# A change to a kernel

A Trainium2 kernel in raw Bass. Each change is traced through the code before it is run; then its result is given, and at the end why.

## The inputs

From the reference program:

~~~python
kernel_name = 'mk_early_fusion_d4_tok_img768_r4_f5456f'
~~~

The reference program's inputs, by name, type and shape:

~~~text
x: float32 [16, 1, 256, 256]
txt: float32 [16, 128, 192]
L0_tok_w: float32 [192, 1024]
L0_tok_b: float32 [192]
L0_attn_Wq: float32 [192, 192]
L0_attn_Wk: float32 [192, 192]
L0_attn_Wv: float32 [192, 192]
L0_ffn_router_w: float32 [8, 192]
L0_ffn_Wg: float32 [8, 768, 192]
L0_ffn_Wu: float32 [8, 768, 192]
L0_ffn_Wd: float32 [8, 192, 768]
L1_attn_Wqkv: float32 [576, 192]
L1_attn_Wproj: float32 [192, 192]
L1_attn_bproj: float32 [192]
L1_attn_s_q: float32 []
L1_attn_s_k: float32 []
L1_attn_s_v: float32 []
L1_attn_s_attn: float32 []
L1_attn_s_after: float32 []
L1_ffn_Wr: float32 [16, 192]
L1_ffn_W1: float32 [16, 192, 768]
L1_ffn_b1: float32 [16, 768]
L1_ffn_W2: float32 [16, 768, 192]
L1_ffn_b2: float32 [16, 192]
L2_attn_W_qkv: float32 [192, 576]
L2_attn_W_proj: float32 [192, 192]
L2_attn_b_proj: float32 [192]
L2_attn_gamma: float32 [192]
L2_attn_beta: float32 [192]
L2_attn_random_features: float32 [64, 16]
L2_ffn_weights_in: float32 [21, 192]
L2_ffn_weights_out: float32 [21, 192]
L3_attn_w_qkv: float32 [576, 192]
L3_attn_w_proj: float32 [192, 192]
L3_attn_b_proj: float32 [192]
L3_ffn_phi: float32 [64, 16, 192]
L3_ffn_ln_g: float32 [64, 192]
L3_ffn_ln_b: float32 [64, 192]
L3_ffn_w1: float32 [64, 192, 384]
L3_ffn_b1: float32 [64, 384]
L3_ffn_w2: float32 [64, 384, 192]
L3_ffn_b2: float32 [64, 192]
~~~

## The kernel

This version passes the check below. Parts that the changes do not touch are left out, as marked.

~~~python
from contextlib import ExitStack
import numpy as np
import concourse.bass as bass
from concourse import mybir
F32 = mybir.dt.float32
BF16 = mybir.dt.bfloat16
I32 = mybir.dt.int32
U32 = mybir.dt.uint32
ALU = mybir.AluOpType
ACT = mybir.ActivationFunctionType
AXX = mybir.AxisListType.X
B, N, D = 16, 192, 192
H2 = 96
TILES = 2 * B
T = B * N
LANES = 2
TURNS = B // LANES
HEADS, DH = 12, 16
GROUPS = 3
ROUND = 12582912.0
EPS = 1e-5
def ds(start, size):
    return bass.ds(start, size)
class Core:
    def __init__(self, nc, ctx):
# ... lines 26 to 31 stand in the diff
        return (ctx or self.ctx).enter_context(self.nc.sbuf_tensor(name, shape, dt))
    def ps(self, name, shape, ctx, dt=F32):
        return ctx.enter_context(self.nc.psum_tensor(name, shape, dt))
    def sem(self, name):
        s = self.nc.alloc_semaphore(name=name)
        self.sems.append(s)
        return s
# ... lines 39 to 45 left out
def embed(k, patchesT, tok_wT, tok_b, txt, visits):
    nc, h = k.nc, k.h
    PF, PT = 1024, 64
    FC = PF // 128
    with ExitStack() as ctx:
        pat = [k.sb(f"pat{u}", [128, FC, 128], ctx=ctx) for u in range(LANES)]
        w = k.sb("tok_w", [128, FC, D], ctx=ctx)
        bias = k.sb("tok_bias", [1, D], ctx=ctx)
# ... lines 54 to 56 left out
        pat_in, w_in, txt_in = [k.sem(f"pat_in{u}") for u in range(LANES)], k.sem("tokw_in"), k.sem("txt_in")
        consts, embedded, stored = k.sem("tok_consts"), k.sem("embedded"), k.sem("emb_stored")
        turns = B // 2 // LANES
        src = patchesT.rearrange("(c p) t -> p c t", p=128)
        block = ctx.enter_context(nc.Block())
        @block.sync
        def _(sp):
            sp.dma_start(w[:], tok_wT.rearrange("(c p) n -> p c n", p=128)).then_inc(w_in, 16)
            sp.dma_start(bias[:], tok_b).then_inc(w_in, 16)
            with sp.Fori(0, turns) as i:
                for u in range(LANES):
                    sp.wait_ge(embedded, i * LANES + u + 1)
                    sp.dma_start(pat[u][:], src[:, :, ds((i * LANES + u) * 128, 128)]).then_inc(pat_in[u], 16)
# ... lines 70 to 89 left out
        def _(pe):
            pe.wait_ge(w_in, 32)
            pe.wait_ge(consts, 3)
            with pe.Fori(0, turns) as i:
                for u in range(LANES):
                    pe.wait_ge(pat_in[u], i * 16 + 16)
                    pe.wait_ge(stored, i * LANES + u + 1)
                    pe.matmul(acc[u][:, 0:D], ones[:], bias[:], start=True, stop=False)
# ... lines 98 to 101 left out
        def _(dve):
            nc.vector.memset(k.rstd[:, 0:1], 0.0).then_inc(stored, LANES)
            nc.vector.memset(k.rstd[:, 1:2], 0.0).then_inc(embedded, LANES)
            with dve.Fori(0, turns) as i:
                for u in range(LANES):
                    dve.wait_ge(embedded, LANES + i * LANES + u + 1)
# ... lines 108 to 157 stand in the diff
            last = pe.transpose(out[:, dh * N + th * H2:dh * N + th * H2 + H2],
                                rows[:, th, dh * H2:dh * H2 + H2], k.ident[0:H2, 0:H2])
    return last
def split2(x):
    return x.rearrange("p (a n) -> p a n", a=2)
def attention0(k, WqT, WkT, WvT):
    nc, h = k.nc, k.h
    with ExitStack() as ctx:
# ... lines 166 to 168 left out
        rows, xT, qT, kT, v = (lanes(x, [H2, 2, D]) for x in ("rows", "xT", "qT", "kT", "v"))
# ... lines 170 to 172 left out
        S = {x: k.sem(f"a0_{x}") for x in (
# ... lines 174 to 179 left out
        def _(sp):
            for w, src in ((wq, WqT), (wk, WkT), (wv, WvT)):
                sp.dma_start(w[:], halves(src)).then_inc(S["w_in"], 16)
        @block.tensor
        def _(pe):
            pe.wait_ge(S["w_in"], 48)
            with pe.Fori(0, TURNS) as i:
# ... lines 187 to 221 left out
        def _(act):
            with act.Fori(0, TURNS) as i:
# ... lines 224 to 230 left out
                for u in range(LANES):
                    act.wait_ge(S["nmax"], i * LANES + u + 1)
                    for t in range(2):
                        last = nc.scalar.activation(prob[u][:, t, :], view(u, 0)[:, t, :], ACT.Exp,
                                                    bias=nmax[u][:, t:t + 1], accum_out=psum_[u][:, t:t + 1])
                    last.then_inc(S["prob"], 1)
        @block.vector
        def _(dve):
            with dve.Fori(0, TURNS) as i:
# ... lines 240 to 244 left out
                for u in range(LANES):
                    dve.wait_ge(S["scores"], i * LANES + u + 1)
                    nc.vector.tensor_reduce(nmax[u][:], view(u, 0), AXX, ALU.max, negate=True).then_inc(S["nmax"], 1)
                for u in range(LANES):
                    dve.wait_ge(S["probs_turned"], i * LANES + u + 1)
                    nc.vector.tensor_copy(probT[u][:], view(u, 1)).then_inc(S["probT"], 1)
                    nc.vector.tensor_scalar(den[u][:], psum_[u][:], float(D) ** 0.5, None, ALU.mult).then_inc(S["den"], 1)
                    dve.wait_ge(S["den"], i * LANES + u + 1)
                    nc.vector.reciprocal(rden[u][:], den[u][:]).then_inc(S["rden"], 1)
# ... lines 254 to 262 left out
FC = FF // 128
# ... lines 264 to 266 left out
def norm_and_score(k, name, routerT, logits, E, keep):
    nc, h = k.nc, k.h
    with ExitStack() as ctx:
        w = k.sb(f"{name}_router", [H2, 2, E], ctx=ctx)
        rows = [k.sb(f"{name}_rows{u}", [H2, 2, D], ctx=ctx) for u in range(LANES)]
# ... lines 272 to 274 left out
        w_in, rowed, turned, copied, kept, scored, logged = (
            k.sem(f"{name}_{x}") for x in ("w_in", "rowed", "turned", "copied", "kept", "scored", "logged"))
# ... lines 277 to 281 left out
        def _(dve):
            nc.vector.memset(rows[0][:, 0, 0:1], 0.0).then_inc(kept, LANES)
            with dve.Fori(0, TURNS) as i:
                for u in range(LANES):
                    dve.wait_ge(kept, i * LANES + u + 1)
                    normed_rows(k, rows[u], i, u).then_inc(rowed, 1)
                    if keep:
                        dve.wait_ge(rowed, i * LANES + u + 1)
                        hb = h[:, ds((i * LANES + u) * 2, 2), :]
# ... lines 291 to 296 left out
        def _(pool):
            with pool.Fori(0, TURNS) as i:
                for u in range(LANES):
                    pool.wait_ge(rowed, i * LANES + u + 1)
                    nc.gpsimd.tensor_copy(k.cent[:, ds((i * LANES + u) * 2, 2), :], rows[u][:]).then_inc(kept, 1)
# ... lines 302 to 321 left out
def route(k, name, logits, gate, wts, place_of, expert_of, E, probs_first):
# ... lines 323 to 325 left out
    with ExitStack() as ctx:
# ... lines 327 to 343 left out
        before = k.ps(f"{name}_before", [128, 512], ctx)
        total = k.ps(f"{name}_total", [128, 512], ctx)
        step, counted, to_exp, exped, masked, summed = (
            k.sem(f"{name}_{x}") for x in ("step", "counted", "to_exp", "exped", "masked", "summed"))
# ... lines 348 to 375 left out
        def _(dve):
# ... lines 377 to 381 left out
            def running_sum(a, b, n, axis):
                d = 1
                while d < n:
                    at = (lambda x, lo, hi: x[:, lo:hi]) if axis == 1 else None
# ... lines 386 to 448 left out
def add_expert_biases(k, name, gate, b2, E):
    nc, h = k.nc, k.h
    with ExitStack() as ctx:
        w = k.sb(f"{name}_b2", [E, D], ctx=ctx)
        rows = [k.sb(f"{name}_g{u}", [H2, 2, E], ctx=ctx) for u in range(LANES)]
# ... lines 454 to 456 left out
        w_in, rowed, turned, copied, summed = (k.sem(f"{name}_g{x}") for x in ("w_in", "rowed", "turned", "copied", "summed"))
# ... lines 458 to 462 left out
        def _(dve):
            with dve.Fori(0, TURNS) as i:
                for u in range(LANES):
                    nc.vector.tensor_copy(rows[u][:], gate[:, ds((i * LANES + u) * 2, 2), :]).then_inc(rowed, 1)
                for u in range(LANES):
                    dve.wait_ge(summed, i * LANES + u + 1)
                    hb = h[:, ds((i * LANES + u) * 2, 2), :]
# ... lines 470 to 491 left out
def send(k, name, visits, place_of):
    nc = k.nc
    with ExitStack() as ctx:
# ... lines 495 to 497 left out
        def _(pool):
            for t in range(TILES):
                for r in range(2):
                    pool.indirect_dma_start(out=visits, out_offset=bass.IndirectOffsetOnAxis(ap=place_of[:, r, t:t + 1], axis=0),
                                            in_=k.cent[:, t, :], in_offset=None).then_inc(sent, 16)
            pool.wait_ge(sent, 16 * 2 * TILES)
def experts(k, name, visits, answers, expert_of, E, w_in1, w_in2, w_down, b1):
# ... lines 505 to 508 left out
    with ExitStack() as ctx:
# ... lines 510 to 513 left out
        bias = None if gated else two("b1_", [128, FC])
        rows, xT = two("vrows", [128, RC, D]), two("vxT", [H2, 2, ROWS])
# ... lines 516 to 520 left out
        loaded = [k.sem(f"{name}_loaded{r}") for r in range(2)]
        rowed = [k.sem(f"{name}_vrowed{r}") for r in range(2)]
        stored = [k.sem(f"{name}_vstored{r}") for r in range(2)]
        turned, copied, lifted, gates, hidden, lowered, outed = (
            k.sem(f"{name}_v{x}") for x in ("turned", "copied", "lifted", "gates", "hidden", "lowered", "outed"))
# ... lines 526 to 528 left out
        def _(sp):
            with sp.Fori(0, NT // 2) as i:
                for r in range(2):
# ... lines 532 to 538 left out
                    else:
                        sp.dma_start(bias[r][:], b1[ds(e, 1)].rearrange("o p c -> p (o c)")).then_inc(loaded[r], 16)
# ... lines 541 to 572 left out
        def _(act):
            with act.Fori(0, NT // 2) as i:
# ... lines 575 to 577 left out
                for r in range(2):
                    n = i * 2 + r
                    for j in range(FC):
# ... lines 581 to 584 left out
                        else:
                            nc.scalar.activation(hid[r][:, j, :], pg[j % 3][:, 0:ROWS], ACT.Gelu,
                                                 bias=bias[r][:, j:j + 1]).then_inc(hidden, 1)
# ... lines 588 to 594 left out
        def _(dve):
            for at, (of, ahead) in enumerate(((stored[0], 16), (stored[1], 16), (lowered, 2), (outed, 2), (hidden, 3))):
                nc.vector.memset(out[0][:, 0, at:at + 1], 0.0).then_inc(of, ahead)
            with dve.Fori(0, NT // 2) as i:
                for r in range(2):
                    n = i * 2 + r
                    if gated:
                        for j in range(FC):
                            dve.wait_ge(gates, n * FC + j + 1)
                            nc.vector.tensor_tensor(hid[r][:, j, :], silu[j % 2][:], pg[j % 3][:, ROWS:2 * ROWS],
                                                    ALU.mult).then_inc(hidden, 1)
# ... lines 606 to 610 left out
def collect(k, name, answers, wts, place_of, parts=4):
    nc, h = k.nc, k.h
    with ExitStack() as ctx:
        got = [k.sb(f"{name}_got{r}", [H2, TILES, D], ctx=ctx) for r in range(2)]
        come = [k.sem(f"{name}_come{p}") for p in range(parts)]
        scaled, added = k.sem(f"{name}_scaled"), k.sem(f"{name}_added")
# ... lines 617 to 626 left out
        def _(dve):
            for p in range(parts):
                at = slice(p * n, p * n + n)
                dve.wait_ge(come[p], 32 * n)
                for r in range(2):
                    nc.vector.tensor_tensor(got[r][:, at, :], got[r][:, at, :],
                                            wts[r][:, at].unsqueeze(2).broadcast_to([H2, n, D]), ALU.mult).then_inc(scaled, 1)
                for r in range(2):
                    dve.wait_ge(scaled, 2 * p + r + 1)
# ... lines 636 to 657 left out
HR = HEADS // ROUNDS
# ... lines 659 to 663 left out
        for which in range(2):
# ... lines 665 to 679 left out
def attention1(k, wqk_src, wv_src, wproj_src, bias_src, steps_src):
    nc, h = k.nc, k.h
    LO, HI, TOP = -4.0, 3.0, 7.0
    with ExitStack() as ctx:
# ... lines 684 to 686 left out
        bias = k.sb("a1_bias", [H2, D], ctx=ctx)
# ... lines 688 to 692 left out
        rows, xT = lanes("rows", [H2, 2, D]), lanes("xT", [H2, 2, D])
# ... lines 694 to 698 left out
        at = lanes("at", [H2, HR, 2 * N], BF16)
# ... lines 700 to 702 left out
        S = {x: k.sem(f"a1_{x}") for x in (
            "loaded", "consts", "biased", "rows", "turned", "xT", "qkv", "scaled", "clipped", "qkv_ready", "scores",
# ... lines 705 to 707 left out
        def both(u, j):
            return split2(bank[u][0:H2, j, 0:2 * D])
        @block.sync
        def _(sp):
            sp.dma_start(wqk[:], halves(wqk_src)).then_inc(S["loaded"], 16)
            sp.dma_start(wv[:], halves(wv_src)).then_inc(S["loaded"], 16)
            sp.dma_start(wp[:], halves(wproj_src)).then_inc(S["loaded"], 16)
            sp.dma_start(bias[:], bias_src.broadcast_to([H2, D])).then_inc(S["loaded"], 16)
            sp.dma_start(s[:], steps_src.broadcast_to([128, 5])).then_inc(S["loaded"], 16)
# ... lines 717 to 724 stand in the diff
            with pe.Fori(0, TURNS) as i:
                for u in range(LANES):
                    pe.wait_ge(S["rows"], i * LANES + u + 1)
                    turn(pe, k, bank[u][0:H2, 3, :], rows[u]).then_inc(S["turned"], 1)
                for u in range(LANES):
                    pe.wait_ge(S["xT"], i * LANES + u + 1)
                    project_padded(pe, bank[u], xT[u], wqk, wv).then_inc(S["qkv"], 1)
                for r in range(ROUNDS):
# ... lines 733 to 742 left out
                    for u in range(LANES):
                        pe.wait_ge(S["at_ready"], (i * ROUNDS + r) * LANES + u + 1)
                        for n in range(HR):
                            c = (r * HR + n) * DH
                            for t in range(2):
                                for m in range(2):
                                    last = pe.matmul(bank[u][0:H2, 3, t * D + c:t * D + c + DH],
                                                     at[u][:, n, m * N + t * H2:m * N + t * H2 + H2],
# ... lines 751 to 756 left out
                for u in range(LANES):
                    pe.wait_ge(S["oT"], i * LANES + u + 1)
                    times_turned(pe, both(u, 1), oT[u], wp).then_inc(S["projected"], 1)
        @block.scalar
        def _(act):
            act.wait_ge(S["consts"], 2)
            with act.Fori(0, TURNS) as i:
                for u in range(LANES):
                    act.wait_ge(S["turned"], i * LANES + u + 1)
                    nc.scalar.activation(xT[u][:], both(u, 3), ACT.Copy).then_inc(S["xT"], 1)
                for u in range(LANES):
# ... lines 768 to 771 left out
                    nc.scalar.activation(v_s[u][:], both(u, 3), ACT.Identity, scale=inv[0:H2, 2:3]).then_inc(S["scaled"], 1)
# ... lines 773 to 777 left out
                for u in range(LANES):
                    act.wait_ge(S["out"], i * LANES + u + 1)
                    nc.scalar.activation(o_s[u][:], both(u, 3), ACT.Identity, scale=fac[0:H2, 3:4]).then_inc(S["o_scaled"], 1)
                for u in range(LANES):
                    act.wait_ge(S["o_turned"], i * LANES + u + 1)
                    nc.scalar.activation(oT[u][:], both(u, 0), ACT.Copy).then_inc(S["oT"], 1)
        @block.vector
        def _(dve):
            def rounded(out, x):
                return nc.vector.tensor_scalar(out, x, ROUND, ROUND, ALU.add, ALU.subtract)
            dve.wait_ge(S["loaded"], 80)
            nc.vector.reciprocal(inv[:], s[:]).then_inc(S["consts"], 1)
            nc.vector.tensor_scalar(fac[:, 0:1], s[:, 0:1], s[:, 1:2], DH ** -0.5 / N, ALU.mult, ALU.mult)
            nc.vector.tensor_scalar(fac[:, 2:3], s[:, 3:4], s[:, 2:3], None, ALU.mult).then_inc(S["clipped"], LANES)
            dve.wait_ge(S["consts"], 1)
            dve.wait_ge(S["clipped"], LANES)
            nc.vector.tensor_scalar(fac[:, 1:2], fac[:, 0:1], inv[:, 3:4], None, ALU.mult)
            nc.vector.tensor_scalar(fac[:, 3:4], fac[:, 2:3], inv[:, 4:5], None, ALU.mult).then_inc(S["consts"], 1)
            with dve.Fori(0, TURNS) as i:
                for u in range(LANES):
                    normed_rows(k, rows[u], i, u).then_inc(S["rows"], 1)
                for u in range(LANES):
                    dve.wait_ge(S["scaled"], i * LANES + u + 1)
# ... lines 801 to 806 left out
                for r in range(ROUNDS):
                    for u in range(LANES):
# ... lines 809 to 812 left out
                        nc.vector.tensor_scalar(at[u][:], at_c[u][:], ROUND, None, ALU.subtract).then_inc(S["at_ready"], 1)
                for u in range(LANES):
                    dve.wait_ge(S["o_scaled"], i * LANES + u + 1)
                    nc.vector.tensor_scalar(o_c[u][:], o_s[u][:], LO, HI, ALU.max, ALU.min).then_inc(S["o_clipped"], 1)
                for u in range(LANES):
                    dve.wait_ge(S["o_clipped"], i * LANES + u + 1)
# ... lines 819 to 825 stand in the diff
VA = DH + 1
def attention3(k, wqk_src, wv_src, wproj_src, bias_src):
    nc, h = k.nc, k.h
    SCALE = DH ** -0.5
    with ExitStack() as ctx:
        wqk = k.sb("a3_wqk", [H2, 2, 2 * PAD], ctx=ctx)
        wv = k.sb("a3_wv", [H2, 2, D], ctx=ctx)
        wp = k.sb("a3_wp", [H2, 2, D], ctx=ctx)
        bias = k.sb("a3_bias", [H2, D], ctx=ctx)
        def lanes(name, shape, dt=F32):
            return [k.sb(f"a3_{name}{u}", shape, dt, ctx=ctx) for u in range(LANES)]
        rows, xT = lanes("rows", [H2, 2, D]), lanes("xT", [H2, 2, D])
# ... lines 838 to 843 left out
        S = {x: k.sem(f"a3_{x}") for x in (
            "loaded", "biased", "ones", "rows", "turned", "xT", "qkv", "qkv_copied", "scores", "top", "below",
            "prob", "p_turned", "probT", "out", "rden", "o", "o_turned", "oT", "projected")}
        block = ctx.enter_context(nc.Block())
        def both(u, j):
# ... lines 849 to 854 left out
        def _(sp):
            sp.dma_start(wqk[:], halves(wqk_src)).then_inc(S["loaded"], 16)
            sp.dma_start(wv[:], halves(wv_src)).then_inc(S["loaded"], 16)
            sp.dma_start(wp[:], halves(wproj_src)).then_inc(S["loaded"], 16)
            sp.dma_start(bias[:], bias_src.broadcast_to([H2, D])).then_inc(S["loaded"], 16)
        @block.gpsimd
        def _(pool):
# ... lines 862 to 869 stand in the diff
            with pe.Fori(0, TURNS) as i:
                for u in range(LANES):
                    pe.wait_ge(S["rows"], i * LANES + u + 1)
                    turn(pe, k, bank[u][0:H2, 3, :], rows[u]).then_inc(S["turned"], 1)
                for u in range(LANES):
# ... lines 875 to 905 left out
                for u in range(LANES):
                    pe.wait_ge(S["oT"], i * LANES + u + 1)
                    times_turned(pe, both(u, 1), oT[u], wp).then_inc(S["projected"], 1)
        @block.scalar
        def _(act):
            act.wait_ge(S["ones"], LANES)
            with act.Fori(0, TURNS) as i:
                for u in range(LANES):
                    act.wait_ge(S["turned"], i * LANES + u + 1)
                    nc.scalar.activation(xT[u][:], both(u, 3), ACT.Copy).then_inc(S["xT"], 1)
                for u in range(LANES):
# ... lines 917 to 919 left out
                    nc.scalar.activation(v[u][:, :, :, 0:DH], both(u, 3).rearrange("p t (h e) -> p t h e", h=HEADS),
# ... lines 921 to 928 left out
                for u in range(LANES):
                    act.wait_ge(S["o_turned"], i * LANES + u + 1)
                    nc.scalar.activation(oT[u][:], both(u, 0), ACT.Copy).then_inc(S["oT"], 1)
        @block.vector
        def _(dve):
            with dve.Fori(0, TURNS) as i:
                for u in range(LANES):
                    normed_rows(k, rows[u], i, u).then_inc(S["rows"], 1)
                for r in range(ROUNDS):
                    for u in range(LANES):
# ... lines 939 to 941 left out
                        nc.vector.tensor_reduce(top[u][:], s4, AXX, ALU.max).then_inc(S["top"], 1)
                        dve.wait_ge(S["top"], n + 1)
                        nc.vector.tensor_tensor(below[u][:].rearrange("p n (t m) -> p n t m", t=2), s4,
                                                top[u][:].unsqueeze(3).broadcast_to([H2, HR, 2, N]),
                                                ALU.subtract).then_inc(S["below"], 1)
                for u in range(LANES):
                    dve.wait_ge(S["out"], i * LANES + u + 1)
                    nc.vector.reciprocal(rden[u][:], sums(u)[:, :, :, DH]).then_inc(S["rden"], 1)
                    dve.wait_ge(S["rden"], i * LANES + u + 1)
                    nc.vector.tensor_tensor(o[u][:].rearrange("p t (h e) -> p t h e", h=HEADS),
                                            sums(u)[:, :, :, 0:DH],
                                            rden[u][:].unsqueeze(3).broadcast_to([H2, 2, HEADS, DH]),
# ... lines 954 to 960 stand in the diff
HALF_HEADS = HEADS // 2
PAIRS = HEADS // 2
def attention2(k, wqkv_src, feat_src, wproj_src, bias_src):
    nc, cent = k.nc, k.cent
    EPS_N = 1e-6 * FEATURES
    with ExitStack() as ctx:
        w = k.sb("a2_w", [H2, 2, 3 * D], ctx=ctx)
        wp = k.sb("a2_wp", [H2, 2, D], ctx=ctx)
        bias = k.sb("a2_bias", [H2, D], ctx=ctx)
# ... lines 970 to 973 left out
        rows, xT, qT, kT, q2, k2 = (lanes(x, [H2, 2, D]) for x in ("rows", "xT", "qT", "kT", "q2", "k2"))
# ... lines 975 to 981 left out
        S = {x: k.sem(f"a2_{x}") for x in (
# ... lines 983 to 985 left out
        def both(u, j):
# ... lines 987 to 990 left out
        def _(sp):
            sp.dma_start(w[:], halves(wqkv_src)).then_inc(S["loaded"], 16)
            sp.dma_start(wp[:], halves(wproj_src)).then_inc(S["loaded"], 16)
            sp.dma_start(bias[:], bias_src.broadcast_to([H2, D])).then_inc(S["loaded"], 16)
# ... lines 995 to 1002 left out
        def _(pe):
            pe.wait_ge(S["loaded"], 80)
            with pe.Fori(0, TURNS) as i:
# ... lines 1006 to 1008 left out
                for u in range(LANES):
# ... lines 1010 to 1016 left out
                    times_turned(pe, both(u, 2), xT[u], w[:, :, 2 * D:3 * D]).then_inc(S["qkv"], 1)
# ... lines 1018 to 1053 left out
                for u in range(LANES):
                    pe.wait_ge(S["oT"], i * LANES + u + 1)
                    times_turned(pe, both(u, 3), oT[u], wp).then_inc(S["projected"], 1)
        @block.scalar
        def _(act):
            act.wait_ge(S["preset"], 2 * LANES)
            with act.Fori(0, TURNS) as i:
                for u in range(LANES):
                    act.wait_ge(S["turned"], i * LANES + u + 1)
                    nc.scalar.activation(xT[u][:], both(u, 0), ACT.Copy).then_inc(S["xT"], 1)
                for u in range(LANES):
# ... lines 1065 to 1069 left out
                    nc.scalar.activation(v[u][:, :, :, 0:DH], both(u, 2).rearrange("p t (h e) -> p t h e", h=HEADS),
# ... lines 1071 to 1079 left out
                for u in range(LANES):
                    act.wait_ge(S["o_turned"], i * LANES + u + 1)
                    nc.scalar.activation(oT[u][:], both(u, 2), ACT.Copy).then_inc(S["oT"], 1)
        @block.vector
        def _(dve):
            dve.wait_ge(S["preset"], 2 * LANES)
            with dve.Fori(0, TURNS) as i:
                for u in range(LANES):
                    normed_rows(k, rows[u], i, u).then_inc(S["rows"], 1)
                for u in range(LANES):
                    dve.wait_ge(S["kv_sums"], i * LANES + u + 1)
                    src = bank[u][:, 0, 0:PAIRS * 2 * VA].rearrange("p (a e) -> p a e", a=PAIRS)
                    nc.vector.tensor_copy(kv[u][0:64, :, 0:VA], src[0:64, :, 0:VA])
                    nc.vector.tensor_copy(kv[u][64:128, :, VA:2 * VA], src[64:128, :, VA:2 * VA]).then_inc(S["kv"], 1)
                for u in range(LANES):
# ... lines 1095 to 1097 left out
                    nc.vector.reciprocal(rden[u][:], den[u][:]).then_inc(S["rden"], 1)
                    dve.wait_ge(S["rden"], i * LANES + u + 1)
                    nc.vector.tensor_tensor(o[u][:].rearrange("p t (h e) -> p t h e", h=HEADS),
                                            sums(u)[:, :, :, 0:DH],
                                            rden[u][:].unsqueeze(3).broadcast_to([H2, 2, HEADS, DH]),
                                            ALU.mult).then_inc(S["o"], 1)
                for u in range(LANES):
                    dve.wait_ge(S["projected"], i * LANES + u + 1)
                    nc.vector.tensor_tensor(y[u][:], both(u, 3), rows[u][:], ALU.add).then_inc(S["y"], 1)
                    dve.wait_ge(S["y"], i * LANES + u + 1)
                    nc.vector.tensor_tensor(cent[:, ds((i * LANES + u) * 2, 2), :], y[u][:],
                                            bias[:].unsqueeze(1).broadcast_to([H2, 2, D]), ALU.add)
def add_normed(k, gamma_src, beta_src, parts=4):
    nc, h, cent = k.nc, k.h, k.cent
    with ExitStack() as ctx:
# ... lines 1113 to 1119 stand in the diff
        def _(sp):
            sp.dma_start(gamma[:], gamma_src.broadcast_to([H2, D])).then_inc(loaded, 16)
            sp.dma_start(beta[:], beta_src.broadcast_to([H2, D])).then_inc(loaded, 16)
        @block.gpsimd
        def _(pool):
            pool.wait_ge(loaded, 32)
            for p in range(parts):
                at = slice(p * n, p * n + n)
                nc.gpsimd.tensor_tensor(h[:, at, :], h[:, at, :], beta[:].unsqueeze(1).broadcast_to([H2, n, D]),
                                        ALU.add).then_inc(moved, 1)
# ... lines 1130 to 1147 stand in the diff
DEPTH = 11
def walk_tree(k, logits, coeff):
    nc = k.nc
    LAST = NODES - 1
    with ExitStack() as ctx:
        def big(x, n=NODES):
            return k.sb(f"tree_{x}", [H2, TILES, n], ctx=ctx)
        seen, right, act, got = big("seen"), big("right"), big("gelu"), big("got")
        a, b = big("a", 1), big("b", 1)
        step, gelued = k.sem("tree_step"), k.sem("tree_gelued")
# ... lines 1158 to 1162 left out
        def _(dve):
            done = [0]
            def link(ins):
                done[0] += 1
                ins.then_inc(step, 1)
                dve.wait_ge(step, done[0])
# ... lines 1169 to 1174 left out
            while first <= LAST:
                end = min(2 * first + 1, NODES)
                here = slice(first, end)
                link(tt(got[:, :, here], seen[:, :, here], act[:, :, here], ALU.mult))
                whole = min(end, (NODES - 1) // 2)
                if whole > first:
                    up = slice(first, whole)
                    lo, hi = 2 * first + 1, 2 * whole + 1
                    for x, out in ((seen, seen), (got, coeff)):
                        link(tt(out[:, :, lo + 1:hi:2], x[:, :, up], right[:, :, up], ALU.mult))
                        link(tt(out[:, :, lo:hi:2], x[:, :, up], out[:, :, lo + 1:hi:2], ALU.subtract))
                if end > max(whole, first):
                    up = slice(max(whole, first), end)
                    if 2 * first + 1 <= LAST:
                        link(nc.vector.tensor_reduce(a[:], seen[:, :, up], AXX, ALU.add))
# ... lines 1190 to 1204 left out
SLOTS = EXPERTS3 * PER
# ... lines 1206 to 1208 left out
QC = QS // 128
# ... lines 1210 to 1212 left out
def slots_prepare(k, phiT, xnT, xr, phi, token_row):
    nc = k.nc
    EPS_PHI = 1e-6
    with ExitStack() as ctx:
        sq = k.sb("sp_sq", [H2, 2, SLOTS], ctx=ctx)
        norm, root, scale = (k.sb(f"sp_{x}", [H2, 2, PER], ctx=ctx) for x in ("norm", "root", "scale"))
        rows = [k.sb(f"sp_rows{u}", [H2, 2, D], ctx=ctx) for u in range(LANES)]
# ... lines 1220 to 1222 left out
        S = {x: k.sem(f"sp_{x}") for x in ("loaded", "squared", "normed", "step", "rooted", "scaled", "ones", "rows",
# ... lines 1224 to 1230 left out
        def _(act):
            act.wait_ge(S["loaded"], 16)
            nc.scalar.activation(sq[:], raw[:], ACT.Square).then_inc(S["squared"], 1)
            act.wait_ge(S["normed"], 1)
            nc.scalar.activation(root[:], norm[:], ACT.Sqrt).then_inc(S["rooted"], 1)
# ... lines 1236 to 1251 left out
        def _(pe):
            with pe.Fori(0, TURNS) as i:
# ... lines 1254 to 1256 left out
                for u in range(LANES):
                    pe.wait_ge(S["scaled"], 1)
# ... lines 1259 to 1269 left out
        def _(dve):
            dve.wait_ge(S["squared"], 1)
            nc.vector.tensor_reduce(scale[:], sq[:].rearrange("c a (n p) -> c a p n", p=PER), AXX, ALU.add).then_inc(S["step"], 1)
            dve.wait_ge(S["step"], 1)
            nc.vector.tensor_scalar(norm[:], scale[:], EPS_PHI, None, ALU.add).then_inc(S["normed"], 1)
            dve.wait_ge(S["rooted"], 1)
            nc.vector.reciprocal(scale[:], root[:]).then_inc(S["step"], 1)
            dve.wait_ge(S["step"], 2)
# ... lines 1278 to 1281 left out
            last.then_inc(S["scaled"], 1)
# ... lines 1283 to 1296 left out
def slots_ffn(k, a):
    nc, h, cent = k.nc, k.h, k.cent
    with ExitStack() as ctx:
# ... lines 1300 to 1309 left out
        total = k.sb("s_total", [H2, TILES], ctx=ctx)
# ... lines 1311 to 1313 left out
        ln_g, ln_b, b2 = (k.sb(f"s_{n}", [H2, 2, EXPERTS3], ctx=ctx) for n in ("ln_g", "ln_b", "b2"))
# ... lines 1315 to 1319 left out
        stats, mv = lanes("stats", [128, QC, 6]), lanes("mv", [128, QC, 2])
        ssum, ssq, var, rstd = (lanes(x, [128, QC]) for x in ("ssum", "ssq", "var", "rstd"))
# ... lines 1322 to 1328 left out
        S = {x: k.sem(f"s_{x}") for x in (
# ... lines 1330 to 1333 left out
        loaded = [k.sem(f"s_loaded{r}") for r in range(2)]
        block = ctx.enter_context(nc.Block())
        def pair(u, j, rows=128, n=N):
# ... lines 1337 to 1348 left out
        def _(pool):
# ... lines 1350 to 1354 left out
            with pool.Fori(0, QUARTERS) as q:
                with pool.Fori(0, TURNS) as i:
# ... lines 1357 to 1360 left out
                    for u in range(LANES):
                        n = q * B + i * LANES + u
                        pool.wait_ge(S["var"], n + 1)
                        nc.gpsimd.tensor_tensor(rstd[u][:], var[u][:], half[:], ALU.pow).then_inc(S["rstd"], 1)
                with pool.Fori(0, TURNS) as i:
                    for u in range(LANES):
                        n = q * B + i * LANES + u
                        pool.wait_ge(S["summed"], n + 1)
# ... lines 1369 to 1372 left out
        def _(pe):
            pe.wait_ge(S["ones"], LANES)
            with pe.Fori(0, QUARTERS) as q:
# ... lines 1376 to 1438 left out
                with pe.Fori(0, TURNS) as i:
# ... lines 1440 to 1446 left out
                    for u in range(LANES):
# ... lines 1448 to 1453 left out
                        last.then_inc(S["summed"], 1)
# ... lines 1455 to 1491 left out
        def _(dve):
            nc.vector.memset(cent[:], 0.0)
            nc.vector.memset(total[:], 0.0).then_inc(S["cleared"], 1)
            nc.vector.memset(ssum[0][:], 0.0).then_inc(S["slots"], LANES)
            nc.vector.memset(ssum[1][:], 0.0).then_inc(S["summed"], LANES)
# ... lines 1497 to 1499 left out
            with dve.Fori(0, QUARTERS) as q:
                nc.vector.tensor_copy(quarter[:], phi[:, :, ds(q * QS, QS)]).then_inc(S["quarter"], 1)
                with dve.Fori(0, TURNS) as i:
                    for u in range(LANES):
                        dve.wait_ge(S["logits"], q * B + i * LANES + u + 1)
                        nc.vector.tensor_reduce(slot_low[u][:], pair(u, 0), AXX, ALU.max, negate=True).then_inc(S["slot_low"], 1)
                    for u in range(LANES):
                        dve.wait_ge(S["low_turned"], q * B + i * LANES + u + 1)
                        nc.vector.tensor_tensor(slot_row[u][:], bank[u][0:QC, 2, 0:128].unsqueeze(1).broadcast_to([QC, QC, 128]),
                                                k.ident[0:QC, 0:QC].unsqueeze(2).broadcast_to([QC, QC, 128]),
                                                ALU.mult).then_inc(S["slot_row"], 1)
                    for u in range(LANES):
# ... lines 1512 to 1515 left out
                        nc.vector.tensor_copy(ssum[u][:], pair(u, 2, 128, XA)[:, :, D]).then_inc(S["step"], 1)
                        dve.wait_ge(S["step"], n + 1)
# ... lines 1518 to 1522 left out
                    for u in range(LANES):
                        n = q * B + i * LANES + u
                        dve.wait_ge(S["aggr"], n + 1)
                        nc.vector.tensor_tensor(var[u][:], mv[u][:, :, 1], ssq[u][:], ALU.add).then_inc(S["var"], 1)
                    for u in range(LANES):
                        n = q * B + i * LANES + u
                        dve.wait_ge(S["rstd"], n + 1)
                        for c in range(QC):
                            last = nc.vector.tensor_scalar(normed[u][:, c, :], pair(u, 2, 128, XA)[:, c, 0:D],
                                                           mv[u][:, c, 0:1], rstd[u][:, c:c + 1], ALU.subtract, ALU.mult)
                        last.then_inc(S["normed"], 1)
                with dve.Fori(0, QE // 2) as i:
                    for r in range(2):
# ... lines 1536 to 1538 left out
                        for d in range(2):
                            last = nc.vector.tensor_scalar(xa[r][:, d, :],
                                                           rowsT[:, d, ds(i * 2 + r, 1), :, :].rearrange("c o b p -> c (o b p)"),
                                                           ln_g[:, d, ds(e, 1)], ln_b[:, d, ds(e, 1)], ALU.mult, ALU.add)
                        last.then_inc(S["affine"], 1)
                with dve.Fori(0, TURNS) as i:
# ... lines 1545 to 1549 left out
                    for u in range(LANES):
                        n = q * B + i * LANES + u
                        dve.wait_ge(S["summed"], LANES + n + 1)
                        at = ds((i * LANES + u) * 2, 2)
                        got = pair(u, 1, H2, XA)
                        nc.vector.tensor_tensor(cent[:, at, :], cent[:, at, :], got[:, :, 0:D], ALU.add)
                        nc.vector.tensor_tensor(total[:, at], total[:, at], got[:, :, D], ALU.add).then_inc(S["added"], 1)
            dve.wait_ge(S["added"], QUARTERS * B)
            nc.vector.reciprocal(rtotal[:], total[:]).then_inc(S["finish"], 1)
            dve.wait_ge(S["finish"], 1)
            nc.vector.tensor_tensor(cent[:], cent[:], rtotal[:].unsqueeze(2).broadcast_to([H2, TILES, D]),
                                    ALU.mult).then_inc(S["finish"], 1)
            dve.wait_ge(S["finish"], 2)
            nc.vector.tensor_tensor(h[:], h[:], cent[:], ALU.add)
def load_h(k, a):
    s = k.sem("inj")
# ... lines 1566 to 1568 left out
            sp.dma_start(k.h[:], a["inject"].rearrange("b (a p) d -> p (b a) d", p=H2)).then_inc(s, 16)
            sp.wait_ge(s, 16)
def build(nc, a, out, stages=99, inject=None):
    with ExitStack() as ctx:
        k = Core(nc, ctx)
        rows = tiles_of(16) * ROWS
# ... lines 1575 to 1597 stand in the diff
            steps = [lambda: embed(k, a["patchesT"], a["L0_tok_wT"], a["L0_tok_b"], a["txt"], visits), lambda: load_h(k, a)] + steps[inject:]
        for step in steps[:stages]:
            step()
            if len(nc.free_semaphores) < 60:
                k.layer_done()
        stored = k.sem("out_stored")
# ... lines 1604 to 1608 left out
def layout(x):
# ... lines 1610 to 1624 left out
    for n in ("W1", "W2", "b2"):
# ... lines 1626 to 1630 left out
    for at, qkv, proj, bias in (("L1_attn", "Wqkv", "Wproj", "bproj"), ("L3_attn", "w_qkv", "w_proj", "b_proj")):
        a[f"{at}_WqkT"] = padded(x[f"{at}_{qkv}"][0:2 * D])
        a[f"{at}_WvT"] = x[f"{at}_{qkv}"][2 * D:].T
        a[f"{at}_WprojT"] = x[f"{at}_{proj}"].T
        a[f"{at}_{bias}"] = x[f"{at}_{bias}"].reshape(1, D)
# ... lines 1636 to 1665 left out
~~~

## The check

Each version is built for the chip and then run in the instruction-level simulator with its race detector on. The run must end, and the outputs must be finite and agree with the reference within bounds. A version can fail by a data race, a semaphore race, a deadlock, NaN or inf, wrong values, a read of memory that it has not written, or a refusal by the build. The simulator fills memory that was never written with NaN and refuses most reads of bytes that still belong to an earlier tile. The race detector takes semaphore waits and drains, with what follows from them, as order. Queue order serves between TensorE's matmuls and transposes, except in the row-tile case below; on another engine it does not order a compute instruction's write after an earlier compute instruction's read, whatever the distance. It also counts as data races, when nothing orders them, two engines on one PSUM bank and 32-partition quadrant, reads included; two matmuls from different row tiles of one tiling mode into one bank and quadrant; and two Pool instructions in which different Q7 cores both read or both write the same 16 partitions, the cores being counted from each operand's start partition. A wait on an engine's compute instruction covers its earlier compute instructions. Most reads of SBUF or PSUM bytes last written under another tensor's name are refused, padding included.

## Change 1, to the kernel above

~~~diff
--- before.py
+++ after.py
@@ -26,6 +26,7 @@
         self.nc, self.ctx, self.sems = nc, ctx, []
         self.h = self.sb("h", [H2, TILES, D])
         self.cent = self.sb("cent", [H2, TILES, D])
+        self.mean = self.sb("mean", [H2, TILES])
         self.rstd = self.sb("rstd", [H2, TILES])
         self.ident = self.sb("ident", [128, 128])
     def sb(self, name, shape, dt=F32, ctx=None):
@@ -108,50 +109,47 @@
                     t = (i * LANES + u) * 4
                     nc.vector.tensor_copy(h[0:PT, ds(t, 1), :], acc[u][0:PT, None, 0:D])
                     nc.vector.tensor_copy(h[0:PT, ds(t + 2, 1), :], acc[u][PT:2 * PT, None, 0:D]).then_inc(stored, 1)
-def center(k, name, src=None, parts=4):
-    nc, cent, rstd = k.nc, k.cent, k.rstd
-    h = k.h if src is None else src
-    with ExitStack() as ctx:
-        sq = k.sb(f"{name}_sq", [H2, TILES, D], ctx=ctx)
-        total = k.sb(f"{name}_sum", [H2, TILES], ctx=ctx)
-        mean = k.sb(f"{name}_mean", [H2, TILES], ctx=ctx)
-        var = k.sb(f"{name}_var", [H2, TILES], ctx=ctx)
-        std = k.sb(f"{name}_std", [H2, TILES], ctx=ctx)
-        summed, meaned, centered, squared = (k.sem(f"{name}_{x}") for x in ("summed", "meaned", "centered", "squared"))
-        varied, rooted = k.sem(f"{name}_varied"), k.sem(f"{name}_rooted")
-        n = TILES // parts
+def norm_stats(k, name, src=None):
+    nc = k.nc
+    x = k.h if src is None else src
+    with ExitStack() as ctx:
+        stats = k.sb(f"{name}_stats", [H2, TILES, 6], ctx=ctx)
+        both, apart, squares, spread, within, var, std, warm = (
+            k.sb(f"{name}_{x}", [H2, TILES], ctx=ctx) for x in ("both", "apart", "squares", "spread", "within", "var", "std", "warm"))
+        stepped, varied, rooted, warmed = (k.sem(f"{name}_{x}") for x in ("stepped", "varied", "rooted", "warmed"))
         block = ctx.enter_context(nc.Block())
         @block.vector
         def _(dve):
-            for p in range(parts):
-                at = slice(p * n, p * n + n)
-                nc.vector.tensor_reduce(total[:, at], h[:, at, :], AXX, ALU.add).then_inc(summed, 1)
-                dve.wait_ge(summed, p + 1)
-                nc.vector.tensor_scalar(mean[:, at], total[:, at], 1.0 / D, None, ALU.mult).then_inc(meaned, 1)
-                dve.wait_ge(meaned, p + 1)
-                nc.vector.tensor_tensor(cent[:, at, :], h[:, at, :],
-                                        mean[:, at].unsqueeze(2).broadcast_to([H2, n, D]),
-                                        ALU.subtract).then_inc(centered, 1)
-            for p in range(parts):
-                at = slice(p * n, p * n + n)
-                dve.wait_ge(squared, p + 1)
-                nc.vector.tensor_reduce(total[:, at], sq[:, at, :], AXX, ALU.add).then_inc(summed, 1)
-            dve.wait_ge(summed, 2 * parts)
-            nc.vector.tensor_scalar(var[:], total[:], 1.0 / D, EPS, ALU.mult, ALU.add).then_inc(varied, 1)
+            nc.vector.memset(warm[:], 1.0).then_inc(warmed, 1)
+            for t in range(TILES):
+                last = nc.vector.bn_stats(stats[:, t, :], x[:, t, :])
+            last.then_inc(stepped, 1)
+            dve.wait_ge(stepped, 1)
+            nc.vector.tensor_tensor(both[:], stats[:, :, 1], stats[:, :, 4], ALU.add)
+            nc.vector.tensor_tensor(apart[:], stats[:, :, 1], stats[:, :, 4], ALU.subtract)
+            nc.vector.tensor_tensor(squares[:], stats[:, :, 2], stats[:, :, 5], ALU.add).then_inc(stepped, 1)
+            dve.wait_ge(stepped, 2)
+            nc.vector.tensor_scalar(k.mean[:], both[:], 0.5, None, ALU.mult)
+            nc.vector.scalar_tensor_tensor(out=spread[:], in0=apart[:], scalar=0.25, in1=apart[:],
+                                           op0=ALU.mult, op1=ALU.mult)
+            nc.vector.tensor_scalar(within[:], squares[:], 1.0 / D, EPS, ALU.mult, ALU.add).then_inc(stepped, 1)
+            dve.wait_ge(stepped, 3)
+            nc.vector.tensor_tensor(var[:], spread[:], within[:], ALU.add).then_inc(varied, 1)
             dve.wait_ge(rooted, 1)
-            nc.vector.reciprocal(rstd[:], std[:])
+            nc.vector.reciprocal(k.rstd[:], std[:])
         @block.scalar
         def _(act):
-            for p in range(parts):
-                at = slice(p * n, p * n + n)
-                act.wait_ge(centered, p + 1)
-                nc.scalar.activation(sq[:, at, :], cent[:, at, :], ACT.Square).then_inc(squared, 1)
+            act.wait_ge(warmed, 1)
+            nc.scalar.activation(std[:], warm[:], ACT.Sqrt).then_inc(warmed, 1)
+            act.wait_ge(warmed, 2)
             act.wait_ge(varied, 1)
             nc.scalar.activation(std[:], var[:], ACT.Sqrt).then_inc(rooted, 1)
 def normed_rows(k, out, i, u):
-    b2 = (i * LANES + u) * 2
-    return k.nc.vector.tensor_tensor(out[:], k.cent[:, ds(b2, 2), :],
-                                     k.rstd[:, ds(b2, 2)].unsqueeze(2).broadcast_to([H2, 2, D]), ALU.mult)
+    for t in range(2):
+        at = ds((i * LANES + u) * 2 + t, 1)
+        last = k.nc.vector.tensor_scalar(out[:, t:t + 1, :], k.h[:, at, :], k.mean[:, at], k.rstd[:, at],
+                                         ALU.subtract, ALU.mult)
+    return last
 def turn(pe, k, out, rows):
     for dh in range(2):
         for th in range(2):
@@ -717,8 +715,12 @@
         @block.gpsimd
         def _(pool):
             pool.wait_ge(S["loaded"], 80)
-            nc.gpsimd.tensor_tensor(h[:], h[:], bias[:].unsqueeze(1).broadcast_to([H2, TILES, D]),
-                                    ALU.add).then_inc(S["biased"], 1)
+            with pool.Fori(0, TURNS) as i:
+                for u in range(LANES):
+                    pool.wait_ge(S["rows"], i * LANES + u + 1)
+                    hb = h[:, ds((i * LANES + u) * 2, 2), :]
+                    nc.gpsimd.tensor_tensor(hb, hb, bias[:].unsqueeze(1).broadcast_to([H2, 2, D]),
+                                            ALU.add).then_inc(S["biased"], 1)
         @block.tensor
         def _(pe):
             pe.wait_ge(S["loaded"], 80)
@@ -819,7 +821,7 @@
                     rounded(o[u][:], o_c[u][:]).then_inc(S["o_ready"], 1)
                 for u in range(LANES):
                     dve.wait_ge(S["projected"], i * LANES + u + 1)
-                    dve.wait_ge(S["biased"], 1)
+                    dve.wait_ge(S["biased"], i * LANES + u + 1)
                     hb = h[:, ds((i * LANES + u) * 2, 2), :]
                     nc.vector.scalar_tensor_tensor(out=hb, in0=both(u, 1), scalar=s[0:H2, 4:5], in1=hb,
                                                    op0=ALU.mult, op1=ALU.add)
@@ -862,8 +864,12 @@
             for u in range(LANES):
                 nc.gpsimd.memset(v[u][:], 1.0).then_inc(S["ones"], 1)
             pool.wait_ge(S["loaded"], 64)
-            nc.gpsimd.tensor_tensor(h[:], h[:], bias[:].unsqueeze(1).broadcast_to([H2, TILES, D]),
-                                    ALU.add).then_inc(S["biased"], 1)
+            with pool.Fori(0, TURNS) as i:
+                for u in range(LANES):
+                    pool.wait_ge(S["rows"], i * LANES + u + 1)
+                    hb = h[:, ds((i * LANES + u) * 2, 2), :]
+                    nc.gpsimd.tensor_tensor(hb, hb, bias[:].unsqueeze(1).broadcast_to([H2, 2, D]),
+                                            ALU.add).then_inc(S["biased"], 1)
         @block.tensor
         def _(pe):
             pe.wait_ge(S["loaded"], 64)
@@ -954,7 +960,7 @@
                                             ALU.mult).then_inc(S["o"], 1)
                 for u in range(LANES):
                     dve.wait_ge(S["projected"], i * LANES + u + 1)
-                    dve.wait_ge(S["biased"], 1)
+                    dve.wait_ge(S["biased"], i * LANES + u + 1)
                     hb = h[:, ds((i * LANES + u) * 2, 2), :]
                     nc.vector.tensor_tensor(hb, both(u, 1), hb, ALU.add)
 FEATURES = 64
@@ -1113,7 +1119,7 @@
         gamma = k.sb("gamma", [H2, D], ctx=ctx)
         beta = k.sb("beta", [H2, D], ctx=ctx)
         scaled = k.sb("an_scaled", [H2, TILES, D], ctx=ctx)
-        loaded, step, moved = k.sem("an_loaded"), k.sem("an_step"), k.sem("an_moved")
+        loaded, scaled_, moved, grown = (k.sem(f"an_{x}") for x in ("loaded", "scaled_up", "moved", "grown"))
         n = TILES // parts
         block = ctx.enter_context(nc.Block())
         @block.sync
@@ -1130,18 +1136,19 @@
         @block.vector
         def _(dve):
             for p in range(parts):
-                at = slice(p * n, p * n + n)
-                nc.vector.tensor_tensor(scaled[:, at, :], cent[:, at, :],
-                                        k.rstd[:, at].unsqueeze(2).broadcast_to([H2, n, D]), ALU.mult).then_inc(step, 1)
+                for t in range(p * n, p * n + n):
+                    last = nc.vector.tensor_scalar(scaled[:, t, :], cent[:, t, :], k.mean[:, t:t + 1], k.rstd[:, t:t + 1],
+                                                   ALU.subtract, ALU.mult)
+                last.then_inc(scaled_, 1)
             dve.wait_ge(loaded, 32)
             for p in range(parts):
                 at = slice(p * n, p * n + n)
-                dve.wait_ge(step, p + 1)
+                dve.wait_ge(scaled_, p + 1)
                 nc.vector.tensor_tensor(cent[:, at, :], scaled[:, at, :], gamma[:].unsqueeze(1).broadcast_to([H2, n, D]),
-                                        ALU.mult).then_inc(step, 1)
+                                        ALU.mult).then_inc(grown, 1)
             for p in range(parts):
                 at = slice(p * n, p * n + n)
-                dve.wait_ge(step, parts + p + 1)
+                dve.wait_ge(grown, p + 1)
                 dve.wait_ge(moved, p + 1)
                 nc.vector.tensor_tensor(h[:, at, :], h[:, at, :], cent[:, at, :], ALU.add)
 NODES = 21
@@ -1575,23 +1582,23 @@
         visits = nc.dram_tensor("visits", (rows, D), F32, kind="Internal").ap()
         steps = [
             lambda: embed(k, a["patchesT"], a["L0_tok_wT"], a["L0_tok_b"], a["txt"], visits),
-            lambda: center(k, "n0"),
+            lambda: norm_stats(k, "n0"),
             lambda: attention0(k, a["L0_attn_WqT"], a["L0_attn_WkT"], a["L0_attn_WvT"]),
-            lambda: center(k, "n1"),
+            lambda: norm_stats(k, "n1"),
             lambda: moe(k, "f0", 8, visits, a["L0_ffn_router_wT"], a["L0_ffn_WgT"], a["L0_ffn_WuT"], a["L0_ffn_WdT"], None, None),
-            lambda: center(k, "n2"),
+            lambda: norm_stats(k, "n2"),
             lambda: attention1(k, a["L1_attn_WqkT"], a["L1_attn_WvT"], a["L1_attn_WprojT"], a["L1_attn_bproj"], a["L1_attn_steps"]),
-            lambda: center(k, "n3"),
+            lambda: norm_stats(k, "n3"),
             lambda: moe(k, "f1", 16, visits, a["L1_ffn_WrT"], a["L1_ffn_W1"], None, a["L1_ffn_W2"], a["L1_ffn_b1"], a["L1_ffn_b2"]),
-            lambda: center(k, "n4"),
+            lambda: norm_stats(k, "n4"),
             lambda: attention2(k, a["L2_attn_Wqkv"], a["L2_attn_features"], a["L2_attn_Wproj"], a["L2_attn_b_proj"]),
-            lambda: center(k, "n5", src=k.cent),
+            lambda: norm_stats(k, "n5", src=k.cent),
             lambda: add_normed(k, a["L2_attn_gamma"], a["L2_attn_beta"]),
-            lambda: center(k, "n6"),
+            lambda: norm_stats(k, "n6"),
             lambda: tree_ffn(k, a["L2_ffn_weights_inT"], a["L2_ffn_weights_out"]),
-            lambda: center(k, "n7"),
+            lambda: norm_stats(k, "n7"),
             lambda: attention3(k, a["L3_attn_WqkT"], a["L3_attn_WvT"], a["L3_attn_WprojT"], a["L3_attn_b_proj"]),
-            lambda: center(k, "n8"),
+            lambda: norm_stats(k, "n8"),
             lambda: slots_ffn(k, a),
         ]
         if inject is not None:
~~~

### Trace

1. The hunks, in order.
   - `Core`: adds `k.mean` [96, 32] fp32, 128 bytes per partition, beside `k.rstd`.
   - `center` becomes `norm_stats`: bn_stats over 32 tiles, small [96, 32] tiles, semaphores `stepped`, `varied`, `rooted`, `warmed`. It no longer writes `k.cent`.
   - `normed_rows`: two `tensor_scalar` instructions from `k.h`, `k.mean`, `k.rstd`, instead of one multiply from `k.cent`.
   - attention1 and attention3: the Pool bias add over the whole of `h` becomes 16 adds, each behind `S["rows"]`; the DVE waits on `biased` count up.
   - `add_normed`: centring and scaling from `k.mean` and `k.rstd`; `step` splits into `scaled_` and `grown`.
   - `build`: nine renamed calls.

2. Arithmetic of the statistics. `bn_stats` gives six fields: count, mean, and squared deviations summed over the group, twice. A tile row has 192 elements, so each group has 96. The mean is 0.5·(m1+m4), which is exact pooling for equal counts. The variance is (M2a+M2b)/192 + (m1−m4)²/4. The code takes `squares * 1.0 / D + EPS`, and `apart * 0.25 * apart`, and adds the two. That is the right formula with EPS added once, provided field 2 is count times variance. The Trainium skill does not give the field layout; the 1/D factor fits the usual convention. The genexp's `x` is scoped to itself, so `x` stays `k.h` or `src`.

3. Order inside `norm_stats` on the Vector engine. 32 bn_stats write disjoint `stats[:, t, :]`; the last one increments `stepped` to 1. `dve.wait_ge(stepped, 1)` covers the earlier 31. `both`, `apart` and `squares` are written, the last bringing 2; wait 2. `k.mean`, `spread` and `within` follow, bringing 3; wait 3. `var` increments `varied`. The Vector skill page warns that a same-engine read after a write needs a semaphore; each dependent pair here has one. The final reciprocal reads `std` after `rooted` is 1.

4. Could `warmed` be a semaphore race, with DVE and ACT both adding to it? The DVE memset brings 1. ACT's own increment is issued only after its `wait_ge(warmed, 1)` passes, so only the memset can meet that wait. `wait_ge(warmed, 2)` needs both. The second `Sqrt` overwrites `std`; the wait for 2 shows the first write complete. `warm` is written in full before being read. ACT then needs `varied`, which depends on nothing from ACT, so there is no cycle.

5. Who still relies on `k.cent` holding centred data? `norm_and_score` has Pool writing `k.cent` from `rows[u]`: pairs 0-1, 2-3, up to 30-31 over 16 trips, so all 32 tiles exist before `send` reads them. attention2 writes every pair of `cent` before n5 takes `src=k.cent`. `slots_ffn` does `memset(cent[:], 0.0)` first. `add_normed` now subtracts the mean itself. The body of `slots_prepare` that fills its rows is left out. In the printed lines nothing reads the old centred contents.

6. `normed_rows` operands. Trip i=0, u=0: t=0 reads h tile 0, t=1 tile 1. Trip i=4, u=1: tiles 18 and 19. Trip i=7, u=1: tiles 30 and 31. `out[:, t:t+1, :]` and `k.h[:, at, :]` are both [96, 1, 192]. `k.mean[:, at]` and `k.rstd[:, at]` are [96, 1] fp32 pointer scalars of one dtype, as the Vector skill page requires. Dynamic scalars of this form already stand in `ln_g[:, d, ds(e, 1)]`. All start at partition 0. The returned last instruction increments once, so counts of `rows` and `rowed` stay at one per lane.

7. Since `normed_rows` now reads `h`, does anyone change `h` too early? In `norm_and_score` with `keep`, `dve.wait_ge(rowed, i * LANES + u + 1)` precedes the `hb` lines, covering both reads; the next lane reads other tiles. attention2 writes only `cent` in its printed vector lines. attention0's residual lines are left out; the printed DVE waits on `scores` and `probs_turned` must follow the normalized rows through PE, so a later residual write on DVE would be behind them.
   `add_expert_biases` takes `gate`, which comes only after scoring, so its change of `h` cannot precede the scoring reads.

8. attention1's Pool. Trip n = 2i+u waits `rows` ≥ n+1: 1 at the start, 10 at i=4, u=1, 16 at the end. DVE produces one per lane, 16 in all. The wait covers both reads of that pair, then Pool reads and writes tiles 2n and 2n+1. Meanwhile DVE may read the other lane's pair, which is disjoint. Could DVE add the projection before the bias lands? `dve.wait_ge(S["biased"], i * LANES + u + 1)` needs Pool's add number n+1, and only Pool increments it. At i=0, u=1 it asks for 2, at the end for 16. Pool needs only `loaded` ≥ 80 and `rows`, which DVE gives at the head of the turn, so no deadlock. Every Pool operand starts at partition 0, so each Q7 core keeps to its own partitions.

9. attention3 repeats this with `loaded` 64. The `ones` memsets precede the loop, so ACT is not held. The later `hb` write uses the same counted wait. This closes as in step 8.

10. Buffer reuse of `rows[u]` with two writes per call. In attention1 the preceding turn ends with a wait on `projected`, which follows PE's `turned` read of that lane. In attention2 the reader is also the `y` add, and `dve.wait_ge(S["y"], ...)` shows it finished. In `norm_and_score`, `kept` starts at 2, so the wait for n+1 means Pool has copied rows n−2. The PE-side reads there lie partly in left-out lines, but the split does not start any write earlier than the old single write.

11. `add_normed`. Part 0 covers tiles 0 to 7, part 3 tiles 24 to 31; each part's last instruction raises `scaled_` by one. `wait_ge(scaled_, p + 1)` covers eight reads of `cent` and eight writes of `scaled`, then `cent` is overwritten; `wait_ge(grown, p + 1)` orders the last read. `moved` guards `h` against the Pool add as before. The sem name `an_scaled_up` differs from the tile name `an_scaled`.

12. Space and rounding. `norm_stats` drops a 24 KiB `sq` tile and replaces it with under 2 KiB. Every other stage grows by 128 bytes; its total cannot be formed here. The statistics differ from the old ones only by fp32 rounding, which could flip a rounding step in attention1 or a routing tie, a small risk.

13. Forecast. No fault is found in the printed lines. The riskiest new access is Pool's in-place bias add on `h` beside DVE's reads of `h`; `pool.wait_ge(S["rows"], i * LANES + u + 1)` closes it one way and the counted `biased` wait the other. The remaining doubt is in hidden readers of `k.cent`, the field layout of `bn_stats`, and 128 bytes of space. The version should pass.

Verdict before the run: it passes the check (chance of passing: 86 in 100).

### Result

The version passed the check.

## Why change 1 passed

A near version failed with a data race:

~~~text
RaceCondition: Single-core race (core 0)
WRITE(n0_both) without proper synchronization with prior op READ(n0_both) which is DVE instruction #55, but this WRITE is only synchronized with DVE instructions through #54.
Prior Instruction I-262 : DVE TensorScalarPtr wait:S[n0_stepped]>=2 out=[dt.float32@mean_set:[[32, 96], [1, 32]]] in=[dt.float32@n0_both_set:[[32, 96], [1, 32]], 0.5] op0=AluOpType.mult reverse0=False op1=AluOpType.bypass reverse1=False apply_transpose=False is_tensor_scalar_addr=False is_scalar_tensor_tensor=False is_tensor_tensor_scan=False negate_second_output=False 
[cut]
~~~

From that version to this one:

~~~diff
--- before.py
+++ after.py
@@ -115,6 +115,6 @@
     with ExitStack() as ctx:
         stats = k.sb(f"{name}_stats", [H2, TILES, 6], ctx=ctx)
-        both, apart, squares, spread, var, std, warm = (
-            k.sb(f"{name}_{x}", [H2, TILES], ctx=ctx) for x in ("both", "apart", "squares", "spread", "var", "std", "warm"))
+        both, apart, squares, spread, within, var, std, warm = (
+            k.sb(f"{name}_{x}", [H2, TILES], ctx=ctx) for x in ("both", "apart", "squares", "spread", "within", "var", "std", "warm"))
         stepped, varied, rooted, warmed = (k.sem(f"{name}_{x}") for x in ("stepped", "varied", "rooted", "warmed"))
         block = ctx.enter_context(nc.Block())
@@ -133,7 +133,7 @@
             nc.vector.scalar_tensor_tensor(out=spread[:], in0=apart[:], scalar=0.25, in1=apart[:],
                                            op0=ALU.mult, op1=ALU.mult)
-            nc.vector.tensor_scalar(both[:], squares[:], 1.0 / D, EPS, ALU.mult, ALU.add).then_inc(stepped, 1)
+            nc.vector.tensor_scalar(within[:], squares[:], 1.0 / D, EPS, ALU.mult, ALU.add).then_inc(stepped, 1)
             dve.wait_ge(stepped, 3)
-            nc.vector.tensor_tensor(var[:], spread[:], both[:], ALU.add).then_inc(varied, 1)
+            nc.vector.tensor_tensor(var[:], spread[:], within[:], ALU.add).then_inc(varied, 1)
             dve.wait_ge(rooted, 1)
             nc.vector.reciprocal(k.rstd[:], std[:])
~~~

The easiest place to break was inside `norm_stats`, after `dve.wait_ge(stepped, 2)`. `nc.vector.tensor_scalar(k.mean[:], both[:], 0.5, None, ALU.mult)` reads `both`, and two instructions later, with no wait between, another `tensor_scalar` writes the scaled squares. The passing code sends that result to its own tile, `within[:]`, so nothing in this group overwrites an operand that an earlier member reads.

The near version sent it to `both[:]`. Its message names the earlier read: DVE #55, writing `mean` from `n0_both` times 0.5. The new write is synchronized only through #54. That fits the wait for `stepped` at 2, which covers the writes of `both`, `apart` and `squares` but not the read that follows. The writer's own record is cut. It is the `both[:]` line, the only line in the near diff that overwrites `both` after the mean is taken.

The deciding rule is the check's: outside TensorE, queue order does not order a compute instruction's write after an earlier compute instruction's read, whatever the distance. Nothing later needs a new wait. `dve.wait_ge(stepped, 3)` covers `spread` and `within` before `var` reads them. Whether the near version would go wrong on a chip was not run.

The trace in hindsight. The pass was reached without testing the decisive risk. Step 3 came nearest: it lists `k.mean`, `spread` and `within` and checks each read after a write, but never asks whether a write in the group lands on an operand still being read. Step 13 instead ranks Pool's bias add as riskiest; that access is correctly closed by the counted `rows` and `biased` waits. The pass settles, for the simulator, the `bn_stats` field layout, the space and hidden readers of `k.cent`. Steps 5, 7 and 10 rested partly on left-out lines.

To carry over. When a chain of small VectorE instructions is rewritten with few waits, check each output tile against the inputs of earlier instructions since the last wait, not only reads after writes; a reused scratch tile needs a wait that covers its last reader or an explicit drain, or else the result goes to a tile of its own.
